# A change to a kernel

A Trainium2 kernel in raw Bass. Each change is traced through the code before it is run; then its result is given, and at the end why.

## The inputs

From the reference program:

~~~python
kernel_name = 'mk_metaformer_d1_conv_nchw384_r2_755444'
~~~

The reference program's inputs, by name, type and shape:

~~~text
x: float32 [16, 192, 32, 32]
L0_conv_weight: float32 [192, 1, 7, 7]
L0_ffn_W1: float32 [768, 192]
L0_ffn_b1: float32 [768]
L0_ffn_W2: float32 [192, 768]
L0_ffn_b2: float32 [192]
~~~

## The kernel

This version passes the check below.

~~~python
import concourse.bass as bass
from concourse import mybir
from contextlib import ExitStack
F32 = mybir.dt.float32
F16 = mybir.dt.float16
ALU = mybir.AluOpType
ACT = mybir.ActivationFunctionType
AX = mybir.AxisListType
P = 128
B, C, H, W = 16, 192, 32, 32
PIX = H * W
HID = 4 * C
KS, PAD = 7, 3
GROUPS = 5
C1 = C - P
HALF = PIX // 2
QTR = HALF // 2
RB = 4
NB = H // RB
NN = B * NB
PAIRS = B // 2
SG = 16
NSG = C // SG
BLK = NN * SG
CG = 4
NCG = C // CG
UW = 64
NQ = 3 * RB
WW = CG * NQ * W
KW = CG // 2 * KS * W
KP = 8
XSC = 16.0
QB, QEPS = 128.0, 1e-5
CLIP = 127.99999237060547
MT = HID // P
RP1 = HID // GROUPS // 3
RP2 = C // GROUPS
FT = (B // GROUPS * GROUPS) * 2
GT = FT // GROUPS
OW = HALF + QTR
WTN = (3 * HID + MT * C) // 2
PREP = 14
ARENA = 52480
YR, Y2R = 9, 8
YC = 3
KEPT = 4
LAGA = GT
LAGH = LAGA + 1
LAG2 = LAGH + 1
LAGE = LAG2 + 1
LAGF = LAGE + GT
VBLK = {k: (0, 1, 2, 3, 8, 9, 10) if k < PAIRS - 2 else tuple(range(9)) for k in range(PAIRS)}
BATCH = ((0, 2), (2, 6), (6, 10), (10, 15))
BSTEP = (-2, -1, 0, 1)
FREED = {3: 2, 4: 3, 5: 3, 6: 4, 7: 4, 8: 4}
PNORM = range(1, 8)
THIRD, FOURTH = 5, 26
BUFS = [(0, 1, 0, 1, 0, 2)[u] if u <= THIRD else (1, 0, 2)[u % 3] if u < FOURTH else (3, 2, 1, 0)[(u - FOURTH) % 4]
        for u in range(NCG)]
ROOM = {THIRD: 3, FOURTH: 23}
HA, HL, LP = 2, 4, 3
LAST = FT - LAGH
ORDER = {False: (*range(HA, MT), *range(HA)), True: (*range(LP, MT), *range(LP))}
def build(nc, x, cw, w1, b1, w2, b2, out):
    ctx = ExitStack()
    with ctx:
        arena = ctx.enter_context(nc.sbuf_tensor("arena", [P, ARENA], F32))
        def view(at, words, dt=F32):
            v = arena[:, at:at + words]
            return v if dt == F32 else v.bitcast(dt)
        def sb(name, shape, dt=F32):
            return ctx.enter_context(nc.sbuf_tensor(name, shape, dt))
        def sem(name):
            return ctx.enter_context(nc.semaphore(name))
        kz_d = nc.dram_tensor("kz_d", (NCG, W, CG * KS * W), F32).ap()
        park_d = nc.dram_tensor("park_d", (2 * (B - KEPT), P, RB * C), F32).ap()
        X1 = view(0, NN * C).rearrange("p (n c) -> p n c", n=NN)
        XB = NN * C
        XN = view(XB, C * NN).rearrange("p (c n) -> p c n", c=C)
        R = XB + C * NN
        PW = 3 * PIX
        nat = [view(at, PW).rearrange("p (s n) -> p s n", s=3) for at in (XB - 2 * NB * C, R)]
        KX = view(2 * 2 * NB * C, W * KW)[0:2 * NCG].rearrange("p (w s a u) -> p w s a u", w=W, s=CG // 2, a=KS)
        spare = XB + WW + WTN + GROUPS * (3 * C + HID)
        wb_at = [R, R + WW, XB, spare]
        assert WW <= NN * CG * ROOM[THIRD] and spare + WW <= XB + NN * CG * ROOM[FOURTH]
        WF = [view(at, WW) for at in wb_at]
        WB = [w.rearrange("p (c d m) -> p d c m", d=3, c=CG) for w in WF]
        at = XB + WW
        WT = view(at, WTN)
        W1A, W1M, W1Q = [WT[:, i * HID // 2:(i + 1) * HID // 2].bitcast(F16) for i in range(3)]
        W2T = WT[:, 3 * HID // 2:WTN].bitcast(F16).rearrange("p (m c) -> p m c", m=MT)
        at += WTN
        w1w = view(at, GROUPS * 3 * C).rearrange("p (g n) -> p g n", g=GROUPS)
        at += GROUPS * 3 * C
        w2w = view(at, GROUPS * HID).rearrange("p (g n) -> p g n", g=GROUPS)
        assert at + GROUPS * HID <= XB + 6 * BLK
        w1s = [w1w[:, g, 0:3 * C // 2].bitcast(F16).rearrange("p (r c) -> p r c", r=3) for g in range(GROUPS)]
        w2s = [w2w[:, g, 0:HID // 2].bitcast(F16).rearrange("p (m f) -> p m f", m=MT) for g in range(GROUPS)]
        TT = view(XB, 2 * 3 * HALF // 2, F16).rearrange("p (r k n) -> p r k n", r=2, k=3)
        assert 3 * HALF <= WW
        at = XB + WW + WTN
        TN = view(at, 2 * RB * C).rearrange("p (r j c) -> p r j c", r=2, j=RB)
        at += 2 * RB * C
        Y2 = view(at, Y2R * OW).rearrange("p (r n) -> p r n", r=Y2R)
        ST2 = view(at, 5 * NB * 6).rearrange("p (n k) -> p n k", n=5 * NB)
        DF2 = view(at + 5 * NB * 6, 5 * NB)
        at += Y2R * OW
        XL = [view(at + i * C * RB, C * RB).rearrange("p (n c) -> p n c", n=RB) for i in range(3)]
        at += 3 * C * RB
        XF = [view(at + i * C * RB, C * RB).rearrange("p (n c) -> p n c", n=RB) for i in range(2)]
        at += 2 * C * RB
        HI = view(at, MT * HALF, F16).rearrange("p (r m n) -> p r m n", r=2, m=MT)
        SA = view(at, NN * 6).rearrange("p (n k) -> p n k", n=NN)
        assert at + NN * 6 <= XB + 8 * BLK and at >= XB + 4 * BLK
        at += MT * HALF
        YB = at
        at = ARENA - P - P // 2
        assert YB + YC * MT * HALF <= at and R + PW <= at and R + 2 * WW <= at
        ones, ident = view(at, P), view(at + P, P // 2, F16)
        KK = 2 * KS * KS
        kraw, kacc = [view(7 * 2 * NB * C - (2 - k) * KK, KK)[0:2 * NCG].rearrange("p (s a b) -> p s a b", s=CG // 2, a=KS)
                      for k in range(2)]
        identf = sb("identf", [P, P])
        b1s = sb("b1s", [P, MT])
        b2s = sb("b2s", [P, 2])
        eps = sb("eps", [P, 2])
        ST = sb("ST", [P, 2 * NB, 6])
        DF = sb("DF", [P, 2 * NB])
        SM = sb("SM", [P, NN])
        VR = sb("VR", [P, NN])
        wsum = sb("wsum", [P, 2 * GROUPS])
        wmean = sb("wmean", [P, 2 * GROUPS])
        am = sb("am", [P, GT])
        am2 = sb("am2", [P, GT])
        gm = sb("gm", [P, 10])
        gs = sb("gs", [P, 2])
        bank = [ctx.enter_context(nc.psum_tensor(f"bank{i}", [P, 512], F32)) for i in range(8)]
        cps = bank[0:4]
        t1a = bank[4][:, 0:480].bitcast(F16)
        t1b = bank[5][:, 0:480].bitcast(F16)
        t2 = [bank[2 + m // 3][:, (m % 3) * 96:(m % 3) * 96 + 95].bitcast(F16).rearrange("p (g q) -> p g q", g=GROUPS)
              for m in range(MT)]
        m1p = bank[0:2]
        m2a, m2b = bank[2], bank[3]
        tA, tB = bank[4], bank[5]
        xA, xB = bank[6], bank[7]
        row = xB[0:1, QTR:QTR + P]
        top = [xB[:, QTR + P + k:QTR + P + k + 1] for k in range(2)]
        consts = sem("consts"); zeroed = sem("zeroed"); ld_k = sem("ld_k"); ker_step = sem("ker_step")
        st_ker = [sem(f"st_ker{i}") for i in range(W // KP)]
        ld_x = [sem(f"ld_x{i}") for i in range(2)]
        tr1 = sem("tr1"); ev_x = sem("ev_x")
        bn = sem("bn"); mom = sem("mom"); bnA = sem("bnA"); mixA = sem("mixA"); mix = sem("mix"); vsum = sem("vsum"); var = sem("var")
        sd = sem("sd"); rs = sem("rs"); nm = sem("nm")
        xnA = sem("xnA"); xnV = sem("xnV"); blank = sem("blank")
        ld_wb = [sem(f"ld_wb{i}") for i in range(4)]
        conv = sem("conv"); cev = sem("cev")
        ld_w = sem("ld_w"); ld_b = sem("ld_b"); bias_step = sem("bias_step")
        prep_sum = sem("prep_sum"); prep_tot = sem("prep_tot"); prep_mean = sem("prep_mean")
        prep_sign = sem("prep_sign"); prep_t = sem("prep_t"); prep_done = sem("prep_done")
        st_pk = [sem(f"st_pk{k}") for k in range(PAIRS)]; ld_l = [sem(f"ld_l{i}") for i in range(3)]; ld_f = [sem(f"ld_f{i}") for i in range(2)]
        tnv = sem("tnv"); trP = sem("trP"); trQ = sem("trQ"); thi = sem("thi"); tlo = sem("tlo")
        mm1 = sem("mm1"); ev1 = sem("ev1"); amx = sem("amx")
        gmx = sem("gmx"); gall = sem("gall"); gsc_t = sem("gsc_t"); gsc = sem("gsc")
        gelu = sem("gelu"); hiA = sem("hiA"); hiV = sem("hiV"); lo2 = sem("lo2"); lo2v = sem("lo2v")
        mm2 = [sem("mm2a"), sem("mm2b")]; ev2 = sem("ev2"); amx2 = sem("amx2")
        gmx2 = sem("gmx2"); gtr = [sem(f"gtr{i}") for i in range(2)]; gone = [sem(f"gone{i}") for i in range(2)]; gall2 = sem("gall2"); gsc2_t = sem("gsc2_t"); gsc2 = sem("gsc2")
        xps = sem("xps"); xpl = sem("xpl"); ld_g = [sem(f"ld_g{i}") for i in range(GT - 1)]; fin = sem("fin"); f15 = sem("f15")
        st_o = [sem(f"st_o{i}") for i in range(Y2R)]; st_f15 = sem("st_f15")
        block = ctx.enter_context(nc.Block())
        def x1half(h, parked):
            return X1[:, RB * h:RB * h + RB, :] if parked is None or h < 2 * KEPT else parked
        def yslot(u):
            r = u % YR
            at = YB + r * MT * HALF if r < YC else KEPT * NB * C + (r - YC) * MT * HALF
            return view(at, MT * HALF).rearrange("p (g n) -> p g n", n=QTR)
        def low_half(u, m0, m1):
            y = yslot(u)[:, 2 * m0:2 * m1, :].bitcast(F16)
            return y.rearrange("p g (n e) -> p g n e", e=2)[:, :, :, 0]
        def hib(u, m0, m1):
            return HI[:, u % 2, m0:m1, :].rearrange("p m (h n) -> p (m h) n", n=QTR)
        def ha(u):
            return HL if u >= LAST else HA
        def lows(u):
            return 2 * (u + 1) if u < LAST else 2 * LAST + u + 1 - LAST
        early = list(range(FT - GT + 1, FT))
        at = XB + WW + WTN
        XE = [*XL, *(view(at + i * RB * C, RB * C).rearrange("p (n c) -> p n c", n=RB) for i in range(2))]
        turned = {v: pair for v, pair in zip(early, ((bank[0], bank[1]), (tA, tB), (m2a, m2b), (xA, xB), (bank[0], bank[1])))}
        def turn(u):
            return turned.get(u, (xA, xB))
        def conv_out_parts(g):
            return X1[:, :, g * CG:(g + 1) * CG], cps[g % 4][:, :].rearrange("p (c n) -> p n c", c=CG)
        def uses(u):
            return BUFS[:u + 1].count(BUFS[u])
        def user_before(u):
            return max((k for k in range(u) if BUFS[k] == BUFS[u]), default=-1)
        def mean1(k):
            return SM[:, 2 * NB * (k % 3):2 * NB * (k % 3 + 1)]
        def var1(k):
            return VR[:, 2 * NB * (k % 3):2 * NB * (k % 3 + 1)]
        KER_STEPS = 8 + W + 1
        def unit_pieces(k):
            return [i for i in range(W // KP) if i * KP * KW < (k - 1) * 2 * NB * C and (i + 1) * KP * KW > (k - 2) * 2 * NB * C]
        def batch_of(i):
            return next(k for k, (a, z) in enumerate(BATCH) if a <= i < z)
        def taken(i):
            return batch_of(i) + 1
        def load_bands(q, u, rows):
            q.wait_ge(blank, 1 if u < THIRD else 2 if u < FOURTH else 3)
            if user_before(u) >= 0:
                q.wait_ge(conv, user_before(u) + 1)
            for r in rows:
                dst = WF[BUFS[u]][r * W:(r + 1) * W].rearrange("p (c q) -> p c q", c=CG)
                q.dma_start(dst[:, :, (r + 1) * W:(r + 1 + KS) * W], kz_d[u].rearrange("w (c q) -> w c q", c=CG)) \
                    .then_inc(ld_wb[BUFS[u]], 16)
        def store_upper(q, u, slot, done):
            for e in range(2):
                at = u % 2 * HALF + e * QTR
                q.dma_start(out[u // 2, P:C, at:at + QTR], Y2[e * C1:(e + 1) * C1, slot, HALF:OW]).then_inc(done, 16)
        @block.sync
        def _(sp):
            for h in range(2):
                sp.dma_start(kraw[h * NCG:(h + 1) * NCG], cw.rearrange("(g h s) o a b -> h g (s o) a b", h=2, s=CG // 2)[h]) \
                    .then_inc(ld_k, 16)
            def load_x(k):
                t = nat[k % 2]
                sp.dma_start(t[:, 0:2, :], x[2 * k:2 * k + 2, 0:P, :].rearrange("b c n -> c b n")).then_inc(ld_x[k % 2], 16)
                for e in range(2):
                    sp.dma_start(t[e * C1:(e + 1) * C1, 2, :], x[2 * k + e, P:C, :]).then_inc(ld_x[k % 2], 16)
            load_x(0)
            load_x(1)
            for k in range(2, PAIRS):
                i = k - 2
                if i < W // KP:
                    sp.wait_ge(ker_step, 8 + KP * (i + 1))
                    for h in range(2):
                        sp.dma_start(kz_d[:, KP * i:KP * (i + 1), h * KW:(h + 1) * KW],
                                     KX[h * NCG:(h + 1) * NCG, KP * i:KP * (i + 1)].rearrange("p w s a u -> p w (s a u)")) \
                            .then_inc(st_ker[i], 16)
                sp.wait_ge(tr1, NB * (k - 1))
                load_x(k)
            for done in st_ker:
                sp.wait_ge(done, 32)
            for u in range(NCG):
                load_bands(sp, u, range(RB) if u < 2 else range(RB // 2))
            sp.wait_ge(cev, NCG)
            for k in range(KEPT // 2, PAIRS):
                a = 4 * (k - KEPT // 2)
                sp.dma_start(park_d[a:a + 4].rearrange("h p m -> p h m"), X1[:, 2 * NB * k:2 * NB * (k + 1), :]
                             .rearrange("p (h n) c -> p h (n c)", h=4)).then_inc(st_pk[k], 16)
            def bring_on(h):
                sp.dma_start(XL[h % 3].rearrange("p n c -> p (n c)"), park_d[h - 2 * KEPT]).then_inc(ld_l[h % 3], 16)
            def bring_back(h):
                sp.dma_start(XF[h % 2].rearrange("p n c -> p (n c)"), park_d[h - 2 * KEPT]).then_inc(ld_f[h % 2], 16)
            def store(u, slot, done):
                b, half = u // 2, u % 2
                sp.dma_start(out[b, 0:P, half * HALF:(half + 1) * HALF], Y2[:, slot, 0:HALF]).then_inc(done, 16)
                if u not in early:
                    store_upper(sp, u, slot, done)
            for h in range(2):
                sp.wait_ge(f15, 2 * (h + 1))
                store(FT + h, Y2R - 2 + h, st_f15)
            sp.wait_ge(st_pk[KEPT // 2], 16)
            for h in range(2 * KEPT, 2 * KEPT + 3):
                bring_on(h)
            bring_back(2 * KEPT)
            bring_back(2 * KEPT + 1)
            for k in range(KEPT // 2 + 1, PAIRS):
                sp.wait_ge(st_pk[k], 16)
            for s in range(FT + LAGF + 2):
                h = s + 1
                if 2 * KEPT + 3 <= h < FT:
                    sp.wait_ge(tnv, h - 2)
                    bring_on(h)
                u = s - LAGF - 1
                if 0 <= u < FT:
                    sp.wait_ge(fin, u + 1)
                    store(u, u % Y2R, st_o[u % Y2R])
                    if 2 * KEPT <= u < early[0] - 2:
                        bring_back(u + 2)
                if s == FT:
                    sp.wait_ge(tnv, FT)
                    for i, h in enumerate(early):
                        if i == 3:
                            sp.wait_ge(trQ, FT)
                        sp.dma_start(XE[i].rearrange("p n c -> p (n c)"), park_d[h - 2 * KEPT]).then_inc(ld_g[i], 16)
            for r in range(Y2R):
                sp.wait_ge(st_o[r], 48 * len(range(r, FT, Y2R)))
            sp.wait_ge(st_f15, 96)
        @block.gpsimd
        def _(pool):
            def diagonal(m):
                pool.affine_select(out=m, in_=m, compare_op=ALU.not_equal, fill=1.0, base=0,
                                   pattern=[[-1, P]], channel_multiplier=1).then_inc(consts, 1)
            pool.memset(identf[:, :], 0.0).then_inc(consts, 1)
            pool.wait_ge(consts, 1)
            diagonal(identf[:, :])
            pool.memset(eps[:, 0:1], 1e-6).then_inc(consts, 1)
            pool.memset(eps[:, 1:2], 1e-5 / (XSC * XSC)).then_inc(consts, 1)
            pool.memset(KX[:, W // 2:], 0.0).then_inc(zeroed, 1)
            pool.memset(ident, 0.0).then_inc(consts, 1)
            pool.wait_ge(consts, 5)
            diagonal(ident)
            pool.memset(ones, 1.0).then_inc(consts, 1)
            pool.wait_ge(tr1, NB * PAIRS)
            for i in range(6):
                last = pool.memset(view(R + i * WW // 3, WW // 3), 0.0)
            last.then_inc(blank, 1)
            pool.wait_ge(conv, ROOM[THIRD])
            pool.memset(WF[2], 0.0).then_inc(blank, 1)
            pool.wait_ge(conv, ROOM[FOURTH])
            pool.memset(WF[3], 0.0).then_inc(blank, 1)
            pool.wait_ge(conv, ROOM[FOURTH] + 1)
            for q in range(GROUPS):
                pool.dma_start(w1w[0:RP1, q, :], w1[q * 3 * RP1:(q + 1) * 3 * RP1, :]
                               .rearrange("(p r) c -> p (r c)", r=3)).then_inc(ld_w, 16)
                pool.dma_start(w2w[0:RP2, q, :], w2[q * RP2:(q + 1) * RP2, :]).then_inc(ld_w, 16)
            for m in (W1A, W1M, W1Q):
                pool.memset(m[:, GROUPS * 3 * RP1:], 0.0).then_inc(prep_done, 1)
            pool.memset(W2T[:, :, GROUPS * RP2:], 0.0).then_inc(prep_done, 1)
            def normal(h):
                pool.wait_ge(nm, PAIRS + taken(h // 2))
                if h == PNORM[0]:
                    pool.wait_ge(tnv, h)
                if h >= 2:
                    pool.wait_ge(trQ, h - 1)
                for jj in range(RB):
                    n = RB * h + jj
                    last = pool.tensor_scalar(TN[:, h % 2, jj, :], X1[:, n, :], VR[:, n:n + 1], SM[:, n:n + 1], ALU.mult, ALU.add)
                last.then_inc(tnv, 1)
            for h in PNORM:
                normal(h)
            def low(u, m0, m1):
                for m in range(m0, m1):
                    last = pool.tensor_tensor(out=low_half(u, m, m + 1), in0=yslot(u)[:, 2 * m:2 * m + 2, :],
                                              in1=hib(u, m, m + 1), op=ALU.subtract)
                last.then_inc(lo2, 1)
            for u in range(LAST):
                pool.wait_ge(hiV, u + 1)
                low(u, HA, MT)
                pool.wait_ge(hiA, u + 1)
                low(u, 0, HA)
            for u in range(LAST, FT):
                pool.wait_ge(hiA, u + 1)
                low(u, 0, LP)
        @block.scalar
        def _(act):
            act.dma_start(b1s[:, :], b1.rearrange("(m p) -> p m", p=P), allow_slow_non_contiguous=True).then_inc(ld_b, 16)
            act.dma_start(b2s[:, 0:1], b2[0:P].rearrange("(p o) -> p o", o=1)).then_inc(ld_b, 16)
            for e in range(2):
                act.dma_start(b2s[e * C1:(e + 1) * C1, 1:2], b2[P:C].rearrange("(p o) -> p o", o=1)).then_inc(ld_b, 16)
            act.wait_ge(consts, 4)
            def bring(k):
                for j in range(NB):
                    t = NB * k + j
                    act.wait_ge(tr1, t + 1)
                    if j == 0:
                        for i in unit_pieces(k):
                            act.wait_ge(st_ker[i], 32)
                    if t == NB * 6:
                        act.wait_ge(ker_step, KER_STEPS)
                    if t == NB * (PAIRS - 1):
                        act.wait_ge(tr1, NB * (PAIRS - 1))
                    n = 2 * NB * k + j
                    act.activation(X1[:, n:n + NB + 1:NB, :], bank[t % 8][:, 0:2 * C].rearrange("p (b c) -> p b c", b=2),
                                   ACT.Copy).then_inc(ev_x, 1)
            def deviation(k):
                act.wait_ge(var, k + 1)
                v = var1(k)
                act.activation(v, v, ACT.Sqrt, bias=eps[:, 0:1], scale=1.0 / C).then_inc(sd, 1)
            def normal1(k):
                act.wait_ge(nm, k + 1)
                for n in range(2 * NB):
                    if n not in VBLK[k]:
                        b = 2 * NB * k + n
                        last = act.activation(XN[:, :, b], X1[:, b, :], ACT.Identity, bias=mean1(k)[:, n:n + 1],
                                              scale=var1(k)[:, n:n + 1])
                last.then_inc(xnA, 1)
            for k in range(PAIRS + 1):
                if k == PAIRS - 1:
                    bring(k)
                if k:
                    deviation(k - 1)
                if k < PAIRS - 1:
                    bring(k)
                if k:
                    normal1(k - 1)
            def sign(dst, src, mean):
                act.activation(dst, src, ACT.Sign, bias=mean, scale=1.0).then_inc(prep_sign, 1)
            def signs(i):
                if i < GROUPS:
                    sign(w1s[i][0:RP1], w1w[0:RP1, i, :].rearrange("p (r c) -> p r c", r=3), wmean[0:RP1, i:i + 1])
                else:
                    q = i - GROUPS
                    sign(w2s[q][0:RP2], w2w[0:RP2, q, :].rearrange("p (m f) -> p m f", m=MT),
                         wmean[0:RP2, GROUPS + q:GROUPS + q + 1])
            for done in st_ker:
                act.wait_ge(done, 32)
            for g in range(2, NCG):
                load_bands(act, g, range(RB // 2, RB))
                if g >= 38:
                    act.wait_ge(prep_mean, 2)
                    signs(g - 38)
            n = GROUPS * 3 * RP1
            act.wait_ge(prep_t, 1)
            for dst, src, ch in ((W1A, t1a, slice(0, P)), (W1Q, t1b, slice(0, P)), (W1M, t1a, slice(0, C1)),
                                 (W1M, t1b, slice(C1, P))):
                o = dst[ch, 0:n].rearrange("p (g q r) -> p g r q", g=GROUPS, r=3)
                i = src[ch, :].rearrange("p (g r q) -> p g r q", g=GROUPS, r=3)[:, :, :, 0:RP1]
                act.activation(o, i, ACT.Copy).then_inc(prep_done, 1)
            def second_weights():
                act.wait_ge(prep_t, 2)
                for m in range(MT):
                    act.activation(W2T[:, m, 0:GROUPS * RP2].rearrange("p (g q) -> p g q", g=GROUPS), t2[m], ACT.Copy) \
                        .then_inc(prep_done, 1)
            def x_alone(h):
                act.wait_ge(xps, h + 1)
                act.activation(Y2[:, Y2R - 2 + h, 0:HALF], xA[:, :], ACT.Copy).then_inc(f15, 1)
                act.activation(Y2[:, Y2R - 2 + h, HALF:OW], xB[:, 0:QTR], ACT.Copy).then_inc(f15, 1)
            def deviation2(k):
                a, z = BATCH[k]
                cols = slice(a * NB, z * NB)
                act.wait_ge(var, PAIRS + k + 1)
                act.activation(VR[:, cols], VR[:, cols], ACT.Sqrt, bias=eps[:, 1:2],
                               scale=1.0 / (C * XSC * XSC)).then_inc(sd, 1)
            def token_high(h):
                if h >= 2:
                    act.wait_ge(mm1, MT * (h - 1))
                act.wait_ge(trP, h + 1)
                act.activation(TT[:, h % 2, 0, :], tA[:, :], ACT.Copy).then_inc(thi, 1)
                act.wait_ge(trQ, h + 1)
                act.activation(TT[:, h % 2, 1, :], tB[:, :], ACT.Copy).then_inc(thi, 1)
            def hidden(s, m):
                c = s * MT + m
                act.wait_ge(mm1, c + 1)
                if m == 0:
                    if s >= YR:
                        act.wait_ge(mm2[1], s - YR + 1)
                    elif s >= YC:
                        act.wait_ge(st_pk[KEPT // 2 + s - YC], 16)
                        act.wait_ge(f15, 4)
                        act.wait_ge(var, PAIRS + FREED[s])
                act.activation(yslot(s)[:, 2 * m:2 * m + 2, :], m1p[c % 2][:, :].rearrange("p (h n) -> p h n", h=2),
                               ACT.Identity, bias=b1s[:, m:m + 1], scale=1.0).then_inc(ev1, 1)
            def gelus(u, part):
                act.wait_ge(gsc, u // GT + 1)
                y = yslot(u)[:, 4 * part:4 * part + 4, :]
                act.activation(y, y, ACT.Gelu, scale=gm[:, 5:6]).then_inc(gelu, 1)
            def high(u, m0, m1):
                act.wait_ge(gelu, 3 * (u + 1))
                if u >= 2:
                    act.wait_ge(mm2[1], u - 1)
                last = act.activation(hib(u, m0, m1), yslot(u)[:, 2 * m0:2 * m1, :], ACT.Copy)
                if m1 == ha(u):
                    last.then_inc(hiA, 1)
            def result(u, part):
                if part == 0:
                    if u >= Y2R:
                        act.wait_ge(st_o[u % Y2R], 48 * (u // Y2R))
                    elif u >= Y2R - 2:
                        act.wait_ge(st_f15, 48 * (u - Y2R + 3))
                    act.wait_ge(mm2[0], u + 1)
                    act.activation(Y2[:, u % Y2R, 0:HALF], m2a[:, :], ACT.Identity, bias=b2s[:, 0:1], scale=1.0).then_inc(ev2, 1)
                else:
                    act.wait_ge(mm2[1], u + 1)
                    act.activation(Y2[:, u % Y2R, HALF:OW], m2b[:, 0:QTR], ACT.Identity, bias=b2s[:, 1:2], scale=1.0) \
                        .then_inc(ev2, 1)
            for s in range(-2, FT + LAGF):
                if s == -2:
                    second_weights()
                    deviation2(0)
                    x_alone(0)
                    x_alone(1)
                u, k, w, first = s - LAGA, s - LAGH, s - LAGE, s % GT == 0
                if s > FT and 0 <= w < FT:
                    result(w, 0)
                for m in range(MT):
                    if 0 <= s < FT:
                        hidden(s, m)
                    if m < 2 and 0 <= k < FT and 2 * m < ha(k):
                        high(k, 2 * m, 2 * m + 2)
                    if m == 0 and 0 <= w < FT:
                        result(w, 1)
                    if m == MT - 1 and 0 <= s - LAG2 and s < FT:
                        result(s - LAG2, 0)
                    if m == 2 and 0 <= s + 1 < FT:
                        token_high(s + 1)
                    if m >= 3 and 0 <= u < FT and not first:
                        gelus(u, m - 3)
                    for b in range(1, len(BATCH)):
                        if BSTEP[b] + 1 == s and m == 3:
                            deviation2(b)
                if 0 <= u < FT and first:
                    for part in range(3):
                        gelus(u, part)
            for u in early:
                act.wait_ge(fin, u + 1)
                store_upper(act, u, u % Y2R, st_o[u % Y2R])
        @block.vector
        def _(dve):
            v = nc.vector
            dve.wait_ge(ld_k, 32)
            rev = slice(None, None, -1)
            def rot(s, k):
                w = kraw[:, s, :, :]
                if k == 1:
                    return w[:, :, rev].rearrange("p a b -> p b a")
                if k == 2:
                    return w[:, rev, rev]
                return w[:, rev, :].rearrange("p a b -> p b a")
            n = 0
            for k in (1, 2, 3):
                for s in range(2):
                    v.tensor_tensor(out=kacc[:, s, :, :], in0=(kraw if k == 1 else kacc)[:, s, :, :], in1=rot(s, k),
                                    op=ALU.add).then_inc(ker_step, 1)
                n += 2
                dve.wait_ge(ker_step, n)
            v.tensor_scalar(kacc, kacc, 0.25, None, ALU.mult).then_inc(ker_step, 1)
            v.memset(KX[:, 0:W // 2], 0.0).then_inc(ker_step, 1)
            dve.wait_ge(ker_step, 8)
            for w in range(W):
                if w == W // 2:
                    dve.wait_ge(zeroed, 1)
                u0, u1 = max(0, w - PAD), min(W, w + PAD + 1)
                cols = kacc[:, :, rev, w + PAD + 1 - u1:w + PAD + 1 - u0]
                v.tensor_copy(KX[:, w, :, :, u0:u1], cols[:, :, :, rev]).then_inc(ker_step, 1)
            v.memset(wsum[:, :], 0.0).then_inc(ker_step, 1)
            MIX = 9
            def have(kk):
                k = max(0, kk - PAIRS)
                return min(kk, PAIRS) * 2 * NB + sum(q - p for p, q in BATCH[:k]) * NB
            def merge(kk, st, df, sm, vr):
                dve.wait_ge(bn, have(kk + 1))
                v.tensor_tensor(out=df, in0=st[:, :, 1], in1=st[:, :, 4], op=ALU.subtract).then_inc(mom, 1)
                v.tensor_tensor(out=sm, in0=st[:, :, 1], in1=st[:, :, 4], op=ALU.add).then_inc(mom, 1)
                v.tensor_tensor(out=vr, in0=st[:, :, 2], in1=st[:, :, 5], op=ALU.add).then_inc(mom, 1)
                dve.wait_ge(mom, 4 * kk + 3)
                v.tensor_tensor(out=df, in0=df, in1=df, op=ALU.mult).then_inc(mom, 1)
                dve.wait_ge(mom, 4 * kk + 4)
                v.scalar_tensor_tensor(out=vr, in0=df, scalar=float(C // 4), in1=vr, op0=ALU.mult, op1=ALU.add).then_inc(vsum, 1)
                v.tensor_scalar(sm, sm, -0.5, None, ALU.mult).then_inc(var, 1)
            def stats1(k):
                if k >= 3:
                    dve.wait_ge(xnA, k - 2)
                    dve.wait_ge(xnV, k - 2)
                for j in range(NB):
                    if k == PAIRS - 1 and j == NB // 2:
                        factors1(k - 1)
                    dve.wait_ge(ev_x, NB * k + j + 1)
                    for n in (j, j + NB):
                        v.bn_stats(ST[:, n, :], X1[:, 2 * NB * k + n, :]).then_inc(bn, 1)
                merge(k, ST[:, 0:2 * NB, :], DF[:, 0:2 * NB], mean1(k), var1(k))
            def factors1(k):
                mul, add = var1(k), mean1(k)
                dve.wait_ge(sd, k + 1)
                v.reciprocal(mul, mul).then_inc(rs, 1)
                dve.wait_ge(rs, k + 1)
                v.tensor_tensor(out=add, in0=add, in1=mul, op=ALU.mult).then_inc(nm, 1)
            def normal1(k):
                mul, add = var1(k), mean1(k)
                dve.wait_ge(nm, k + 1)
                for n in VBLK[k]:
                    b = 2 * NB * k + n
                    last = v.tensor_scalar(XN[:, :, b], X1[:, b, :], mul[:, n:n + 1], add[:, n:n + 1], ALU.mult, ALU.add)
                last.then_inc(xnV, 1)
            for k in range(PAIRS + 1):
                if 0 < k < PAIRS - 1:
                    factors1(k - 1)
                    normal1(k - 1)
                if k < PAIRS:
                    stats1(k)
                if k == PAIRS - 1:
                    normal1(k - 1)
                if k == PAIRS:
                    factors1(k - 1)
                    normal1(k - 1)
            def weight_sums(q):
                dve.wait_ge(ld_w, 32 * GROUPS)
                v.reduce_sum(wsum[0:RP1, q:q + 1], w1w[0:RP1, q, :], axis=AX.X).then_inc(prep_sum, 1)
                v.reduce_sum(wsum[0:RP2, GROUPS + q:GROUPS + q + 1], w2w[0:RP2, q, :], axis=AX.X).then_inc(prep_sum, 1)
            def weight_means():
                dve.wait_ge(prep_tot, 1)
                v.tensor_scalar(wmean[:, 0:GROUPS], bank[4][:, 0:GROUPS], -1.0 / (3 * RP1 * C), None, ALU.mult) \
                    .then_inc(prep_mean, 1)
                v.tensor_scalar(wmean[:, GROUPS:], bank[4][:, GROUPS:2 * GROUPS], -1.0 / (RP2 * HID), None, ALU.mult) \
                    .then_inc(prep_mean, 1)
                dve.wait_ge(ld_b, 64)
                v.tensor_scalar(b1s[:, :], b1s[:, :], XSC, None, ALU.mult).then_inc(bias_step, 1)
            def lower_statistics(a, z):
                for n in range(a, z):
                    v.bn_stats(SA[:, n, :], X1[:, n, 0:P]).then_inc(bnA, 1)
            def lower_whole():
                dve.wait_ge(bnA, NN)
                v.tensor_tensor(out=SA[:, :, 0], in0=SA[:, :, 1], in1=SA[:, :, 4], op=ALU.add).then_inc(mixA, 1)
                v.tensor_tensor(out=SA[:, :, 3], in0=SA[:, :, 1], in1=SA[:, :, 4], op=ALU.subtract).then_inc(mixA, 1)
                v.tensor_tensor(out=SA[:, :, 2], in0=SA[:, :, 2], in1=SA[:, :, 5], op=ALU.add).then_inc(mixA, 1)
                dve.wait_ge(mixA, 2)
                v.tensor_tensor(out=SA[:, :, 3], in0=SA[:, :, 3], in1=SA[:, :, 3], op=ALU.mult).then_inc(mixA, 1)
                dve.wait_ge(mixA, 4)
                v.scalar_tensor_tensor(out=SA[:, :, 2], in0=SA[:, :, 3], scalar=float(P // 4), in1=SA[:, :, 2], op0=ALU.mult,
                                       op1=ALU.add).then_inc(mixA, 1)
            PARTS = 14
            for g in range(NCG):
                dve.wait_ge(conv, g + 1)
                dst, src = conv_out_parts(g)
                v.tensor_tensor(out=dst, in0=src, in1=dst, op=ALU.add).then_inc(cev, 1)
                if g == 32:
                    dve.wait_ge(cev, P // CG)
                if 32 <= g < 32 + PARTS:
                    lower_statistics((g - 32) * NN // PARTS, (g - 31) * NN // PARTS)
                if 28 <= g < 28 + GROUPS:
                    weight_sums(g - 28)
                if g == 35:
                    weight_means()
                if g == 32 + PARTS:
                    lower_whole()
            def statistics(k):
                a, z = BATCH[k]
                for n in range(a * NB, z * NB):
                    v.bn_stats(ST2[:, n - a * NB, :], X1[:, n, P:C]).then_inc(bn, 1)
                n0, n1, m = a * NB, z * NB, (z - a) * NB
                sa, sb_, sm, vr, df = SA[:, n0:n1, :], ST2[:, 0:m, :], SM[:, n0:n1], VR[:, n0:n1], DF2[:, 0:m]
                at = MIX * k
                if k == 0:
                    dve.wait_ge(mixA, 5)
                dve.wait_ge(bn, have(PAIRS + k + 1))
                v.tensor_tensor(out=sb_[:, :, 0], in0=sb_[:, :, 1], in1=sb_[:, :, 4], op=ALU.add).then_inc(mix, 1)
                v.tensor_tensor(out=sb_[:, :, 3], in0=sb_[:, :, 1], in1=sb_[:, :, 4], op=ALU.subtract).then_inc(mix, 1)
                v.tensor_tensor(out=df, in0=sb_[:, :, 2], in1=sb_[:, :, 5], op=ALU.add).then_inc(mix, 1)
                dve.wait_ge(mix, at + 2)
                v.tensor_tensor(out=sb_[:, :, 3], in0=sb_[:, :, 3], in1=sb_[:, :, 3], op=ALU.mult).then_inc(mix, 1)
                v.tensor_tensor(out=sa[:, :, 1], in0=sa[:, :, 0], in1=sb_[:, :, 0], op=ALU.subtract).then_inc(mix, 1)
                v.scalar_tensor_tensor(out=sm, in0=sa[:, :, 0], scalar=2.0, in1=sb_[:, :, 0], op0=ALU.mult,
                                       op1=ALU.add).then_inc(mix, 1)
                dve.wait_ge(mix, at + 4)
                v.scalar_tensor_tensor(out=df, in0=sb_[:, :, 3], scalar=float(C1 // 4), in1=df, op0=ALU.mult,
                                       op1=ALU.add).then_inc(mix, 1)
                dve.wait_ge(mix, at + 5)
                v.tensor_tensor(out=sa[:, :, 1], in0=sa[:, :, 1], in1=sa[:, :, 1], op=ALU.mult).then_inc(mix, 1)
                dve.wait_ge(mix, at + 7)
                v.tensor_tensor(out=vr, in0=sa[:, :, 2], in1=df, op=ALU.add).then_inc(mix, 1)
                dve.wait_ge(mix, at + 9)
                v.scalar_tensor_tensor(out=vr, in0=sa[:, :, 1], scalar=P * C1 / (4 * C), in1=vr, op0=ALU.mult,
                                       op1=ALU.add).then_inc(var, 1)
            def scales(k):
                a, z = BATCH[k]
                cols = slice(a * NB, z * NB)
                dve.wait_ge(sd, PAIRS + k + 1)
                v.reciprocal(VR[:, cols], VR[:, cols]).then_inc(rs, 1)
                dve.wait_ge(rs, PAIRS + k + 1)
                v.scalar_tensor_tensor(out=SM[:, cols], in0=SM[:, cols], scalar=-1.0 / 6.0, in1=VR[:, cols], op0=ALU.mult,
                                       op1=ALU.mult).then_inc(nm, 1)
            def normal(h):
                i, half = h // 2, h % 2
                dve.wait_ge(nm, PAIRS + taken(i))
                if i >= KEPT:
                    dve.wait_ge(ld_l[h % 3], 16 * ((h - 2 * KEPT) // 3 + 1))
                if h >= 2:
                    dve.wait_ge(trQ, h - 1)
                if h and h - 1 in PNORM:
                    dve.wait_ge(tnv, h)
                x1 = x1half(h, XL[h % 3])
                for jj in range(RB):
                    n = RB * h + jj
                    last = v.tensor_scalar(TN[:, h % 2, jj, :], x1[:, jj, :], VR[:, n:n + 1], SM[:, n:n + 1], ALU.mult, ALU.add)
                last.then_inc(tnv, 1)
            def token_low(h):
                t = TT[:, h % 2, :, :]
                dve.wait_ge(thi, 2 * h + 2)
                v.tensor_tensor(out=t[:, 2, :], in0=tB[:, :], in1=t[:, 1, :], op=ALU.subtract).then_inc(tlo, 1)
                dve.wait_ge(tlo, 2 * h + 1)
                v.tensor_tensor(out=t[0:C1, 1, :], in0=tA[0:C1, :], in1=t[0:C1, 0, :], op=ALU.subtract).then_inc(tlo, 1)
            def high(u):
                dve.wait_ge(gelu, 3 * (u + 1))
                if u >= 2:
                    dve.wait_ge(mm2[1], u - 1)
                v.tensor_copy(hib(u, ha(u), MT), yslot(u)[:, 2 * ha(u):2 * MT, :]).then_inc(hiV, 1)
                if u >= LAST:
                    dve.wait_ge(hiV, u + 1)
                    low(u, HL, MT)
                    dve.wait_ge(hiA, u + 1)
                    low(u, LP, HL)
            def low(u, m0, m1):
                v.tensor_tensor(out=low_half(u, m0, m1), in0=yslot(u)[:, 2 * m0:2 * m1, :], in1=hib(u, m0, m1),
                                op=ALU.subtract).then_inc(lo2v, 1)
            def largest(u):
                dve.wait_ge(ev1, MT * (u + 1))
                v.tensor_reduce(am[:, u % GT:u % GT + 1], yslot(u), AX.XY, ALU.max, apply_absolute_value=True).then_inc(amx, 1)
                if u % GT == GT - 1:
                    dve.wait_ge(amx, u + 1)
                    v.tensor_reduce(gm[:, 0:1], am[:, :], AX.X, ALU.max).then_inc(gmx, 1)
            def over_row(k, g):
                dve.wait_ge(gtr[k], g)
                v.tensor_reduce(gs[0:1, k:k + 1], row, AX.X, ALU.max).then_inc(gone[k], 1)
            def scale(g):
                dve.wait_ge(gall, g)
                v.tensor_scalar(gm[:, 2:3], top[0], 1.0 / XSC, QEPS, ALU.mult, ALU.add).then_inc(gsc_t, 1)
                v.reciprocal(gm[:, 3:4], top[0]).then_inc(gsc_t, 1)
                dve.wait_ge(gsc_t, 4 * g - 2)
                v.reciprocal(gm[:, 2:3], gm[:, 2:3]).then_inc(gsc_t, 1)
                dve.wait_ge(gsc_t, 4 * g - 1)
                v.tensor_scalar(gm[:, 4:5], gm[:, 2:3], QB / XSC, None, ALU.mult).then_inc(gsc_t, 1)
                dve.wait_ge(gsc_t, 4 * g)
                if g >= 2:
                    dve.wait_ge(gelu, 3 * GT * (g - 1))
                v.tensor_scalar(gm[:, 5:6], gm[:, 3:4], CLIP, gm[:, 4:5], ALU.mult, ALU.min).then_inc(gsc, 1)
            def largest2(u):
                dve.wait_ge(ev2, 2 * (u + 1))
                v.tensor_reduce(am2[:, u % GT:u % GT + 1], Y2[:, u % Y2R, :], AX.X, ALU.max,
                                apply_absolute_value=True).then_inc(amx2, 1)
                if u % GT == GT - 1:
                    dve.wait_ge(amx2, u + 1)
                    v.tensor_reduce(gm[:, 6:7], am2[:, :], AX.X, ALU.max).then_inc(gmx2, 1)
            def scale2(g):
                dve.wait_ge(gall2, g)
                v.tensor_scalar(gm[:, 8:9], top[1], QEPS, None, ALU.add).then_inc(gsc2_t, 1)
                v.reciprocal(gm[:, 7:8], top[1]).then_inc(gsc2_t, 1)
                dve.wait_ge(gsc2_t, 4 * g - 3)
                v.reciprocal(gm[:, 8:9], gm[:, 8:9]).then_inc(gsc2_t, 1)
                dve.wait_ge(gsc2_t, 4 * g - 1)
                v.tensor_scalar(gm[:, 8:9], gm[:, 8:9], QB, None, ALU.mult).then_inc(gsc2_t, 1)
                dve.wait_ge(gsc2_t, 4 * g)
                v.tensor_scalar(gm[:, 9:10], gm[:, 7:8], CLIP, gm[:, 8:9], ALU.mult, ALU.min).then_inc(gsc2, 1)
                dve.wait_ge(gsc2, g)
            def final(u):
                y = Y2[:, u % Y2R, :]
                if u in early:
                    dve.wait_ge(xpl, early.index(u) + 1)
                else:
                    dve.wait_ge(xps, 2 + u + 1)
                ta, tb = turn(u)
                v.scalar_tensor_tensor(out=y[:, 0:HALF], in0=y[:, 0:HALF], scalar=gm[:, 9:10], in1=ta[:, :], op0=ALU.mult, op1=ALU.add)
                v.scalar_tensor_tensor(out=y[:, HALF:OW], in0=y[:, HALF:OW], scalar=gm[:, 9:10], in1=tb[:, 0:QTR],
                                       op0=ALU.mult, op1=ALU.add).then_inc(fin, 1)
            dve.wait_ge(cev, NCG)
            for s in range(-2, FT + LAGF):
                for k in range(1, len(BATCH)):
                    if BSTEP[k] + 2 == s:
                        scales(k)
                g, g2 = s // GT, (s - LAGF) // GT + 1
                first, first2 = s % GT == 0 and 1 <= g <= FT // GT, (s - LAGF) % GT == 0 and 0 <= s - LAGF < FT
                if first:
                    if 0 <= s - LAGH < FT:
                        high(s - LAGH)
                    largest(s - 1)
                    if 0 <= s - LAGF < FT:
                        final(s - LAGF)
                    over_row(0, g)
                if s > 5 and s + 2 < FT:
                    normal(s + 2)
                if not first and 0 <= s - LAGH < FT:
                    high(s - LAGH)
                if first2:
                    over_row(1, g2)
                elif not first and 0 <= s - LAGF < FT:
                    final(s - LAGF)
                if first:
                    scale(g)
                elif 1 <= s <= FT:
                    largest(s - 1)
                if first2:
                    scale2(g2)
                    final(s - LAGF)
                if 0 <= s + 1 < FT:
                    token_low(s + 1)
                for k in range(len(BATCH)):
                    if BSTEP[k] == s:
                        statistics(k)
                if s == -2:
                    scales(0)
                    normal(0)
                if 0 <= s - LAGE < FT:
                    largest2(s - LAGE)
        @block.tensor
        def _(pe):
            t = nc.tensor
            pe.wait_ge(consts, 2)
            for k in range(PAIRS):
                pe.wait_ge(ld_x[k % 2], 48 * (k // 2 + 1))
                for j in range(NB):
                    n = NB * k + j
                    if n >= 8:
                        pe.wait_ge(ev_x, n - 7)
                    o = bank[n % 8][:, 0:2 * C].rearrange("p (b c) -> p b c", b=2)
                    cols = slice(j * P, (j + 1) * P)
                    for b in range(2):
                        t.transpose(o[:, b, 0:P], nat[k % 2][:, b, cols], identf[:, :])
                    t.transpose(o[:, :, P:C], nat[k % 2][:, 2, cols], identf[:, :]).then_inc(tr1, 1)
            pe.wait_ge(xnA, PAIRS)
            pe.wait_ge(xnV, PAIRS)
            pe.wait_ge(ev_x, NB * PAIRS)
            pe.wait_ge(consts, 7)
            def conv_group(g):
                if g >= 4:
                    pe.wait_ge(cev, g - 3)
                pe.wait_ge(ld_wb[BUFS[g]], 16 * RB * uses(g))
                dst = cps[g % 4]
                for c in range(CG):
                    ps = dst[:, c * NN:(c + 1) * NN].rearrange("p (i b) -> p i b", b=NB)
                    xn = XN[:, g * CG + c, :].rearrange("p (i b) -> p i b", b=NB)
                    for db in (0, 1, -1):
                        lo, hi = max(0, -db), min(NB, NB - db)
                        last = t.matmul(ps[:, :, lo:hi], WB[BUFS[g]][:, 1 - db, c, :], xn[:, :, lo + db:hi + db],
                                        start=(db == 0), stop=(db == -1))
                last.then_inc(conv, 1)
            for g in range(NCG):
                conv_group(g)
                if g == 33:
                    pe.wait_ge(prep_sum, 2 * GROUPS)
                    t.matmul(bank[4][:, 0:2 * GROUPS], ones, wsum[:, :], start=True, stop=True).then_inc(prep_tot, 1)
                if g == 43:
                    pe.wait_ge(prep_sign, GROUPS)
                    pe.wait_ge(prep_mean, 2)
                    for q in range(GROUPS):
                        for r in range(3):
                            c = (3 * q + r) * 64
                            t.transpose(t1a[:, c:c + RP1], w1s[q][0:RP1, r, 0:P], ident[0:RP1, 0:RP1])
                            last = t.transpose(t1b[:, c:c + RP1], w1s[q][0:RP1, r, C1:C], ident[0:RP1, 0:RP1])
                    last.then_inc(prep_t, 1)
            def x_back(h, parked, done=xps):
                x1 = x1half(h, parked)
                ta, tb = turn(h)
                for jj in range(RB):
                    t.transpose(ta[:, jj * P:(jj + 1) * P], x1[:, jj, 0:P], identf[:, :])
                for jj in range(2):
                    t.transpose(tb[:, jj * P:(jj + 1) * P], x1[:, 2 + jj, C1:C], identf[:, :])
                for jj in range(2):
                    last = t.transpose(tb[0:C1, jj * P:(jj + 1) * P], x1[:, jj, P:C], identf[:, :])
                last.then_inc(done, 1)
            def tokens(h):
                pe.wait_ge(tnv, h + 1)
                if h >= 1:
                    pe.wait_ge(tlo, 2 * h)
                for jj in range(RB):
                    last = t.transpose(tA[:, jj * P:(jj + 1) * P], TN[:, h % 2, jj, 0:P], identf[:, :])
                last.then_inc(trP, 1)
                for jj in range(RB):
                    last = t.transpose(tB[:, jj * P:(jj + 1) * P], TN[:, h % 2, jj, C1:C], identf[:, :])
                last.then_inc(trQ, 1)
            def hidden(s, m):
                c = s * MT + m
                if m == 0:
                    pe.wait_ge(tlo, 2 * s + 2)
                if c >= 2:
                    pe.wait_ge(ev1, c - 1)
                o = m1p[c % 2][:, :]
                fs = slice(m * P, (m + 1) * P)
                t.matmul(o, W1A[:, fs], TT[:, s % 2, 0, :], start=True, stop=False)
                t.matmul(o, W1M[:, fs], TT[:, s % 2, 1, :], start=False, stop=False)
                t.matmul(o, W1Q[:, fs], TT[:, s % 2, 2, :], start=False, stop=True).then_inc(mm1, 1)
            def as_row(k, largest, g):
                pe.wait_ge(largest, g)
                t.transpose(row, gm[:, 6 * k:6 * k + 1], identf[:, :]).then_inc(gtr[k], 1)
            def to_all(k, done, g):
                pe.wait_ge(gone[k], g)
                t.matmul(top[k], ones[0:1, :], gs[0:1, k:k + 1], start=True, stop=True).then_inc(done, 1)
            def products(u, m):
                return hib(u, m, m + 1), low_half(u, m, m + 1)
            def lower(u, i):
                order = ORDER[u >= LAST]
                m = order[i]
                if i == 0:
                    if u < LAST:
                        pe.wait_ge(lo2, lows(u) - 1)
                    if u >= 1:
                        pe.wait_ge(ev2, 2 * u - 1)
                if u >= LAST and m >= LP:
                    pe.wait_ge(lo2v, 2 * (u - LAST) + (1 if m >= HL else 2))
                if m == 0:
                    pe.wait_ge(lo2, lows(u))
                o = m2a[:, :].rearrange("p (h n) -> p h n", h=2)
                for n, src in enumerate(products(u, m)):
                    last = t.matmul(o, W2T[:, m, 0:P], src, start=(i == n == 0), stop=(i == MT - 1 and n == 1))
                if i == MT - 1:
                    last.then_inc(mm2[0], 1)
            def upper(u):
                if u >= 1:
                    pe.wait_ge(ev2, 2 * u)
                for m in range(MT):
                    for n, src in enumerate(products(u, m)):
                        for e in range(2):
                            last = t.matmul(m2b[e * C1:(e + 1) * C1, 0:QTR], W2T[:, m, P:C], src[:, e, :],
                                            start=(m == n == 0), stop=(m == MT - 1 and n == 1))
                last.then_inc(mm2[1], 1)
            pe.wait_ge(cev, NCG)
            for s in range(-2, FT + LAGF):
                if s == -2:
                    pe.wait_ge(prep_sign, 2 * GROUPS)
                    for m in range(MT):
                        for q in range(GROUPS):
                            last = t.transpose(t2[m][:, q, :], w2s[q][0:RP2, m, :], ident[0:RP2, 0:RP2])
                    last.then_inc(prep_t, 1)
                    for half in range(2):
                        if half:
                            pe.wait_ge(f15, 2)
                        x_back(FT + half, None)
                    continue
                v, u = s + 1 - LAGF, s - LAG2
                if s == -1:
                    tokens(0)
                if s == 0:
                    pe.wait_ge(prep_done, PREP)
                    pe.wait_ge(bias_step, 1)
                g, g2 = s // GT, (s - LAGF) // GT + 1
                first, first2 = s % GT == 0 and 1 <= g <= FT // GT, (s - LAGF) % GT == 0 and 0 <= s - LAGF < FT
                for m in range(MT):
                    if 0 <= s < FT:
                        hidden(s, m)
                    if 0 <= u < FT:
                        lower(u, m)
                    if m == 1 and 0 <= s < FT - 1:
                        tokens(s + 1)
                    if first and m == 2:
                        pe.wait_ge(f15, 4)
                        if s >= LAGF:
                            pe.wait_ge(fin, min(FT, s - LAGF + 1))
                        as_row(0, gmx, g)
                    if first and m == 3:
                        to_all(0, gall, g)
                    if first2 and m == 0:
                        as_row(1, gmx2, g2)
                    if first2 and m == 1:
                        to_all(1, gall2, g2)
                    if m == 4 and 0 <= v < early[0]:
                        if first:
                            pe.wait_ge(gsc, g)
                        pe.wait_ge(f15, 4)
                        if v:
                            pe.wait_ge(fin, v)
                        if v >= 2 * KEPT:
                            pe.wait_ge(ld_f[v % 2], 16 * ((v - 2 * KEPT) // 2 + 1))
                        x_back(v, XF[v % 2])
                if 0 <= u < FT:
                    upper(u)
                if s == FT + 1:
                    pe.wait_ge(ev1, MT * FT)
                    pe.wait_ge(ld_g[0], 16)
                    x_back(early[0], XE[0], xpl)
                    pe.wait_ge(tlo, 2 * FT)
                    pe.wait_ge(ld_g[1], 16)
                    x_back(early[1], XE[1], xpl)
                if s == FT + LAGF - GT:
                    pe.wait_ge(ev2, 2 * FT)
                    pe.wait_ge(ld_g[2], 16)
                    x_back(early[2], XE[2], xpl)
            for i in (3, 4):
                pe.wait_ge(fin, early[i] - 3)
                pe.wait_ge(ld_g[i], 16)
                x_back(early[i], XE[i], xpl)
def kernel(x, L0_conv_weight, L0_ffn_W1, L0_ffn_b1, L0_ffn_W2, L0_ffn_b2):
    import numpy as np
    import concourse.bacc as bacc
    from concourse.bass_utils import run_bass_kernel_spmd
    nc = bacc.Bacc("TRN2", target_bir_lowering=False, num_devices=1)
    arrays, args = {}, []
    for name, a in (("x", np.asarray(x).reshape(B, C, PIX)), ("cw", L0_conv_weight), ("w1", L0_ffn_W1),
                    ("b1", L0_ffn_b1), ("w2", L0_ffn_W2), ("b2", L0_ffn_b2)):
        a = np.ascontiguousarray(a)
        arrays[name] = a
        args.append(nc.dram_tensor(name, a.shape, mybir.dt.from_np(a.dtype), kind="ExternalInput").ap())
    out = nc.dram_tensor("out", (B, C, PIX), F32, kind="ExternalOutput").ap()
    build(nc, *args, out)
    r = run_bass_kernel_spmd(nc, [arrays], core_ids=[0])
    return r.results[0]["out"].reshape(B, C, H, W)
~~~

## The check

Each version is built for the chip and then run in the instruction-level simulator with its race detector on. The run must end, and the outputs must be finite and agree with the reference within bounds. A version can fail by a data race, a semaphore race, a deadlock, NaN or inf, wrong values, a read of memory that it has not written, or a refusal by the build. The simulator fills memory that was never written with NaN and refuses most reads of bytes that still belong to an earlier tile.

## Change 1, to the kernel above

~~~diff
--- before.py
+++ after.py
@@ -216,9 +216,8 @@
                 q.dma_start(dst[:, :, (r + 1) * W:(r + 1 + KS) * W], kz_d[u].rearrange("w (c q) -> w c q", c=CG)) \
                     .then_inc(ld_wb[BUFS[u]], 16)
         def store_upper(q, u, slot, done):
-            for e in range(2):
-                at = u % 2 * HALF + e * QTR
-                q.dma_start(out[u // 2, P:C, at:at + QTR], Y2[e * C1:(e + 1) * C1, slot, HALF:OW]).then_inc(done, 16)
+            at = u % 2 * HALF
+            q.dma_start(out[u // 2, P:C, at:at + HALF].rearrange("c (e n) -> e c n", e=2), Y2[:, slot, HALF:OW]).then_inc(done, 16)
         @block.sync
         def _(sp):
             for h in range(2):
@@ -287,8 +286,8 @@
                             sp.wait_ge(trQ, FT)
                         sp.dma_start(XE[i].rearrange("p n c -> p (n c)"), park_d[h - 2 * KEPT]).then_inc(ld_g[i], 16)
             for r in range(Y2R):
-                sp.wait_ge(st_o[r], 48 * len(range(r, FT, Y2R)))
-            sp.wait_ge(st_f15, 96)
+                sp.wait_ge(st_o[r], 32 * len(range(r, FT, Y2R)))
+            sp.wait_ge(st_f15, 64)
         @block.gpsimd
         def _(pool):
             def diagonal(m):
@@ -458,9 +457,9 @@
             def result(u, part):
                 if part == 0:
                     if u >= Y2R:
-                        act.wait_ge(st_o[u % Y2R], 48 * (u // Y2R))
+                        act.wait_ge(st_o[u % Y2R], 32 * (u // Y2R))
                     elif u >= Y2R - 2:
-                        act.wait_ge(st_f15, 48 * (u - Y2R + 3))
+                        act.wait_ge(st_f15, 64)
                     act.wait_ge(mm2[0], u + 1)
                     act.activation(Y2[:, u % Y2R, 0:HALF], m2a[:, :], ACT.Identity, bias=b2s[:, 0:1], scale=1.0).then_inc(ev2, 1)
                 else:
~~~

### Trace

1. The diff, in order.
 - `store_upper`: the loop over `e` with two DMAs becomes one. DRAM side `out[u // 2, P:C, at:at + HALF].rearrange("c (e n) -> e c n", e=2)`, SBUF side `Y2[:, slot, HALF:OW]`, one increment of 16 on `done`.
 - The tail waits of `sp`: `st_o[r]` goes from 48 to 32 per use, `st_f15` from 96 to 64.
 - `result` on `act`: `st_o[u % Y2R]` goes from 48 to 32 per earlier use. The `st_f15` wait goes from `48 * (u - Y2R + 3)`, which is 48 at u=6 and 96 at u=7, to 64 for both.

2. Constants. B=16 and GROUPS=5, so FT = 30, GT = 6, Y2R = 8. HALF = 512, QTR = 256, OW = 768, C1 = 64. `early` is `range(25, 30)`. LAGA=6, LAGH=7, LAG2=8, LAGE=9, LAGF=15.

3. Addresses of the new DMA. For odd u, `at` = 512, and the DRAM slice is channels 128..191 by pixels 512..1023. After the rearrange its shape is [2, 64, 256] with steps 256, 1024, 1. The old loop sent partitions `e*64 .. e*64+63` to channels 128.. at pixel `u%2*512 + e*256`. In the new order, flat row r = 64e + c meets partition r, the same partition as before. For r = 0: e=0, c=0, pixel `at`. For r = 63: channel 191, pixel `at`. For r = 64: e=1, c=0, pixel `at+256`. For r = 127: channel 191, pixel `at+256`. Each agrees with the old pair. The data land where they did.

4. Legality of the two sides. Is a partition stepped in a later dim of the SBUF side? No: `Y2[:, slot, HALF:OW]` has dim 0 as 128 partitions and a contiguous run of 256 fp32 after it, inside its 768-word row. The Trainium skill's DMA page forbids a non-leading SBUF dim that steps partitions. The blocking here is on the DRAM side, where that page directs it. The last dim is contiguous on both sides, 1 KiB runs, 128 of them, far below the descriptor limit. No cast and no transpose occur, so `sp` and `act` may both issue it.

5. Shapes. The sides hold 2*64*256 = 32768 and 128*256 = 32768 elements, equal, but the ranks differ: [2, 64, 256] against [128, 256]. Would the builder refuse that? Other DMAs of this kernel write matching shapes, for instance `XL[h % 3].rearrange("p n c -> p (n c)")` against `park_d[...]`, so none of them shows an unequal pair. The skill takes k from each side's slowest dim separately: 2 and 128 here, so k = 2 engines. That describes two sides with independently split dims at the instruction level. The builder's own test is not printed; this stays a residual risk and not a finding.

6. Semaphore total at completion. With k = 2 on an HWDGE queue the sequencer writes 14 at once and the last two arrive with the data, 16 in all. So each `store` now gives 16 for the lower part and 16 for the upper part, 32.

7. `st_o` counts. Slot 0 serves u = 0, 8, 16, 24, four uses, 128. `len(range(0, 30, 8))` = 4, wait 128. Slot 6 serves 6, 14, 22, three uses, 96, wait 96. Slot 1 serves 1, 9, 17, 25. For u=25 `store` skips the upper part because 25 is in `early`, and `act` issues it in `for u in early`: still 16 + 16. Slot 5 has u = 5, 13, 21, 29, total 128. No wait exceeds what arrives.

8. The reuse waits. For u=8, `act.wait_ge(st_o[0], 32)`: only store(0) has incremented `st_o[0]`, since store(8) follows `fin` 9, which follows `ev2` of u=8, which follows this wait. So 32 means both DMAs of store(0) landed. For u=16 the value is 64, for u=24 it is 96, with the same chain. For u=29, slot 5, the wait is 96 for u = 5, 13, 21. Can early uppers on `act` mix in? They are issued after the whole step loop, thus after every `result`. No increment from a later use can meet an earlier wait.

9. `st_f15`. `for h in range(2)` stores u = 30 and 31 from slots 6 and 7; neither is in `early`, so `store_upper(sp, ...)` runs: 2 stores * 2 DMAs * 16 = 64. The waits are at u=6 and u=7, both 64, the full total. A wait of 32 at u=6 would have let increments of either store fill the count, which is the hazard the skill describes for two DMAs in flight on one semaphore; 64 excludes it. At u=7 the requirement is again the total. The final `sp.wait_ge(st_f15, 64)` equals the total.

10. Does the stronger wait at u=6 block anything? The second store needs `f15` >= 4, given by `x_alone(1)` at s=-2 on `act`, long before `result(6, 0)` at s=14. `sp` issues both stores before any later wait of its own. The DMAs need nothing else, so 64 is reached. No cycle.

11. Reads of Y2 by the merged DMA. In the old form each DMA read 64 partitions; now one reads 128. All are written: `result(u, 1)` writes `Y2[:, u % Y2R, HALF:OW]` on 128 partitions, `final` rewrites them and increments `fin`, and `sp.wait_ge(fin, u + 1)` precedes. For slots 6 and 7, `x_alone` writes `HALF:OW` on all partitions and `f15` >= 2(h+1) covers both activations. For early u, `act.wait_ge(fin, u + 1)` stands before `store_upper`.

12. Writes to `out`. Lower and upper stores touch channels 0..127 and 128..191, and different u touch different halves or batches. The merged pattern names each element once: offsets 1024c + 256e + n with e < 2, n < 256 do not overlap. No DRAM race.

13. Weighing. The counts close at every slot, and the address map is identical. The riskiest new access is the 3-D DRAM pattern against the 2-D SBUF one; its element order and equal count of 32768 close it for values, and partition stepping is absent. The remaining doubt is a shape refusal in the builder, which no printed line establishes. The forecast is a pass.

Verdict before the run: it passes the check (chance of passing: 70 in 100).

### Result

The version passed the check.

## Why change 1 passed

A near version failed with a semaphore race:

~~~text
SemaphoreRace: Activation (I-1616) waits for semaphore $199 st_f15 >= 32, which can be met by SP (I-301) (incremented it to 32) and also by SP (I-304) (incremented it to 64): on hardware the wait may pass after either.
~~~

From that version to this one:

~~~diff
--- before.py
+++ after.py
@@ -460,5 +460,5 @@
                         act.wait_ge(st_o[u % Y2R], 32 * (u // Y2R))
                     elif u >= Y2R - 2:
-                        act.wait_ge(st_f15, 32 * (u - Y2R + 3))
+                        act.wait_ge(st_f15, 64)
                     act.wait_ge(mm2[0], u + 1)
                     act.activation(Y2[:, u % Y2R, 0:HALF], m2a[:, :], ACT.Identity, bias=b2s[:, 0:1], scale=1.0).then_inc(ev2, 1)
~~~

The merged upper store moves the same bytes. With `rearrange("c (e n) -> e c n", e=2)`, row 64e+c of the DRAM side meets partition 64e+c of `Y2`, as the two old DMAs had it.

The fragile place is `st_f15`, one semaphore shared by the stores of slots 6 and 7. Each store now adds 16 + 16 = 32, and both are issued with no wait on `st_f15` between them. In the near version `32 * (u - Y2R + 3)` made `act` wait for 32 at u=6. The message says that count can be met by SP (I-301) and also by SP (I-304), so reaching 32 does not identify the store of slot 6, which `result(6, 0)` is about to overwrite. `act.wait_ge(st_f15, 64)` demands the full sum of all four DMAs, which one state alone can meet. The rule comes from the message, and the Trainium skill's DMA page gives the hardware ground: two DMAs in flight on one semaphore can fill each other's count.

The per-slot `st_o` waits stay at `32 * (u // Y2R)`. They are safe because the next store of a slot follows `fin`, `ev2` and that very wait. Behaviour on a chip was not run.

The trace in hindsight. The forecast was right. Step 9 decided it: 2 stores of 2 DMAs at 16 give 64, and a wait of 32 at u=6 could be filled by increments of either store. Step 8 closed the `st_o` waits, and step 10 showed that the larger wait cannot block, since the two stores wait only for `f15` at 2 and at 4, and `x_alone` gives both at s=-2. The doubt of step 5, a builder refusing shape [2, 64, 256] against [128, 256], rested on unprinted builder code; the pass settles it for this build.

To carry over. When DMAs are merged and their completion counts rescaled, recompute every wait on a semaphore that several unordered stores share, and check that each counts every increment that can still be in flight at the wait and is ordered neither after the wait nor after the increments it counts, not one store's part alone.
